# A change to a kernel

A Trainium2 kernel in raw Bass. Each change is traced through the code before it is run; then its result is given, and at the end why.

## The inputs

The reference program's inputs, by name, type and shape:

~~~text
L0_attn_x: float32 [32, 256, 128]
L0_attn_W_qkv: float32 [128, 384]
L0_attn_W_out: float32 [128, 128]
L0_ffn_router_w: float32 [8, 128]
L0_ffn_w1: float32 [128, 1536]
L0_ffn_w2: float32 [1536, 128]
~~~

## The kernel

This version passes the check below. Parts that the changes do not touch are left out, as marked.

~~~python
from contextlib import ExitStack
import numpy as np
import concourse.bass as bass
from concourse import mybir
F32 = mybir.dt.float32
F32R = mybir.dt.float32r
ALU = mybir.AluOpType
ACT = mybir.ActivationFunctionType
AX = mybir.AxisListType
B, T, D = 32, 256, 128
P = 128
RT = T // P
BG = 2
TG = BG * RT
NTOK = TG * P
NG = B // BG
NT = B * RT
HEADS, HD = 16, 8
HALF = HD // 2
WIDTHS = [128] * 4 + [256] * 4
EXP = len(WIDTHS)
WTOT = sum(WIDTHS)
NC = WTOT // P
CQ = NC // TG
STAGE = NC // 2
DVE_LOW = ()
DVE_BEHIND = 5
TOPK = 2
TINY = 1.2e-38
KVW = D + HEADS
ROPE_BASE = 500000.0
EPS = 1e-5
SHIFT = 5
T_FIRST, T_LAST = -3, NG + SHIFT - 1
EXPERT = [e for e, w_ in enumerate(WIDTHS) for _ in range(w_ // P)]
class Step:
    def __init__(self, i, a, c, trips):
        self.i, self.a, self.c, self.trips = i, a, c, trips
    def __add__(self, k):
        return Step(self.i, self.a, self.c + k, self.trips)
    def __sub__(self, k):
        return self + (-k)
    def __mul__(self, k):
        return Step(self.i, self.a * k, self.c * k, self.trips)
    @property
    def last(self):
        return self.c + self.a * (self.trips - 1)
    @property
    def value(self):
        return self.i * self.a + self.c
def first(v):
    return v.c if isinstance(v, Step) else v
def last(v):
    return v.last if isinstance(v, Step) else v
def value(v):
    return v.value if isinstance(v, Step) else v
def due(v):
    assert (first(v) > 0) == (last(v) > 0)
    return first(v) > 0
def live(n):
    return first(n) >= 0 and last(n) < NG
def first_time(stream, n):
    return stream and not isinstance(n, Step) and n == 0
def done(n):
    if last(n) <= 0:
        return 0
    if first(n) >= NG:
        return NG
    assert first(n) >= 0 and last(n) <= NG
    return n
def stages(t):
    ns = [t + 3, t + 2, t + 1, t, t - 1, t - 2]
    ns += [t + 3 - SHIFT, t + 2 - SHIFT, t + 1 - SHIFT, t - SHIFT]
    return tuple((n >= 0) + (n > 0) + (n >= NG) for n in ns)
def runs():
    out = []
    for t in range(T_FIRST, T_LAST + 1, 2):
        kind = (stages(t), stages(t + 1))
        if out and out[-1][2] == kind and kind[0] == kind[1]:
            out[-1][1] += 1
        else:
            out.append([t, 1, kind])
    return [(t, trips) for t, trips, _ in out]
def pipeline(eng, iteration):
    for t0, trips in runs():
        if trips == 1:
            for u in range(2):
                iteration(t0 + u, (t0 + u) % 2)
        else:
            with eng.Fori(0, trips) as i:
                for u in range(2):
                    iteration(Step(i, 2, t0 + u, trips), (t0 + u) % 2)
def constant_columns():
    inv = (1.0 / ROPE_BASE ** (np.arange(0, HD, 2, dtype=np.float32) / np.float32(HD))).astype(np.float32)
    ang = np.arange(T, dtype=np.float32)[:, None] * inv[None, :]
    cos, sin = np.cos(ang).astype(np.float32), np.sin(ang).astype(np.float32)
    col_f = np.arange(D) % HALF
# ... lines 98 to 114 left out
    }
    where, at = {}, 0
    for name, v in parts.items():
        where[name] = (at, at + v.shape[1])
        at += v.shape[1]
    return np.concatenate([np.asarray(v, np.float32) for v in parts.values()], 1), where
CONST, WHERE = constant_columns()
def build(nc, x_in, wqkv, wout, router, w1, w2, const, out, rows):
    ctx = ExitStack()
    with ctx:
        def sb(name, shape, dt=F32):
            return ctx.enter_context(nc.sbuf_tensor(name, shape, dt))
        def sem(name):
            return ctx.enter_context(nc.semaphore(name))
        FFN = ("f1", "f2")
        STREAMS = ("f1", "at", "f2")
# ... lines 131 to 151 left out
        xT = {s: xT for s in STREAMS}
        nx = {"f1": 2, "at": 1, "f2": 2}
        x_hi = {s: [sb(f"x_hi_{s}{u}", [P, NTOK], F32R) for u in range(nx[s])] for s in STREAMS}
        x_lo = {s: [sb(f"x_lo_{s}{u}", [P, NTOK], F32R) for u in range(nx[s])] for s in STREAMS}
# ... lines 156 to 200 left out
        before = cc("before").rearrange("p (a b) -> p a b", a=EXP)
        after = cc("after")
        bank = [ctx.enter_context(nc.psum_tensor(f"bank{i}", [P, 512], F32)) for i in range(8)]
# ... lines 204 to 216 left out
        def per(name, keys):
            return {s: sem(f"s_{name}_{s}") for s in keys}
# ... lines 219 to 249 left out
        s_x = per("x", FFN)
        names = "q qr qa qb xq eq qf kv ka kb v xk ek kf state kvm kvs nd den rden attn at atT y x2".split()
        A = {n: sem(f"s_a_{n}") for n in names}
        RSTEPS = 9
        other = {"f1": "f2", "f2": "f1"}
        off = {"f1": 0, "f2": SHIFT}
        def turns(s, t):
            return done(t + 1 + (1 if s == "f2" else 0) - off[other[s]])
# ... lines 258 to 265 left out
        def _(sp):
# ... lines 267 to 293 left out
                sp.dma_start(g_all[s][:].rearrange("p e t -> p (e t)"), flat).then_inc(s_ga[s], 16)
            def store(n):
                if not live(n):
                    return
                g, final = value(n), value(n + 1)
                sp.wait_ge(s_x["f2"], final)
                sp.sem_inc(s_gate_sp, 1)
                sp.dma_start(o_dram[:, bass.ds(g * BG, BG), :], x_rows[:, bass.ds(g * BG, BG), :]) \
                    .then_inc(s_store, 16)
            def iteration(t, par):
                broadcast("f2", t + 1 - SHIFT)
                broadcast("f1", t + 2)
                store(t - SHIFT)
            for u in range(2):
                load(u, u)
            with sp.Fori(0, NG // 2 - 1) as i:
                for u in range(2):
                    load(Step(i, 2, 2 + u, NG // 2 - 1), u)
            pipeline(sp, iteration)
            sp.wait_ge(s_store, NG * 16)
        @block.tensor
        def _(pe):
            mm = nc.tensor.matmul
            def tp_free(t, pos):
                n = [done(m + (pos > k)) for k, m in
                     enumerate((t + 2, t + 1 - SHIFT, t - 1, t + 2 - SHIFT, t + 2))]
                if due(n[0]):
                    pe.wait_ge(s_ex["f1"], value(n[0]))
                if due(n[1]):
                    pe.wait_ge(s_gr["f2"], value(n[1]))
                if due(n[2]):
                    pe.wait_ge(s_xT["at"], value(n[2]))
                if due(n[3]):
                    pe.wait_ge(s_ex["f2"], value(n[3]))
                if due(n[4]):
                    pe.wait_ge(s_gr["f1"], value(n[4]))
            def transpose(s, n, t, pos):
                if not live(n):
                    return
                pe.wait_ge(s_xn[s], value(n + 1))
                tp_free(t, pos)
                for k in range(TG):
                    i = nc.tensor.transpose(tp[:, k * P:(k + 1) * P], xn[s][:, k, :], ident)
                i.then_inc(s_t[s], 1)
            def weight_rows(s, n, t, pos):
                if not live(n):
                    return
                pe.wait_ge(s_gt[s], value(n + 1))
                tp_free(t, pos)
                for k in range(TG):
                    i = nc.tensor.transpose(tp[0:EXP, k * P:(k + 1) * P], g_tok[s][:, k, :], ident)
                i.then_inc(s_ct[s], 1)
            def logits(s, n):
                if not live(n):
                    return
                pe.wait_ge(s_xT[s], value(n + 1))
                if first_time(s == "f1", n):
                    pe.wait_ge(s_router, 16)
                for k in range(TG):
                    i = mm(tp[:, k * P:(k + 1) * P], xT[s][:, k * P:(k + 1) * P], router_sb[:], start=True, stop=True)
                i.then_inc(s_logit[s], 1)
            def up(s, n, c, u, t):
                if not live(n):
                    return
                if c == 0:
                    pe.wait_ge(s_lo[s], value(n + 1))
                    if first_time(s == "f1", n):
                        pe.wait_ge(s_w1lo, 1)
                if c < 2:
# ... lines 363 to 369 left out
                o = hp[c % 2][:]
                mm(o, w1_hi[:, w], x_hi[s][u][:], start=True, stop=False)
                mm(o, w1_hi[:, w], x_lo[s][u][:], start=False, stop=False)
                mm(o, w1_lo[:, w], x_hi[s][u][:], start=False, stop=True).then_inc(s_p1[s], 1)
            def down(s, n, c):
                if not live(n):
# ... lines 376 to 378 left out
                if c == 0:
                    if due(n):
                        pe.wait_ge(s_x[s], value(n))
                    if first_time(s == "f1", n):
                        pe.wait_ge(s_w2lo, 1)
                o = yp[s][:]
# ... lines 385 to 389 left out
            def back(s, n):
                if not live(n):
                    return
                pe.wait_ge(s_yT[s], value(n + 1))
                for k in range(TG):
                    i = nc.tensor.transpose(yp[s][:, k * D:(k + 1) * D], yT[:, k * P:(k + 1) * P], ident)
                i.then_inc(s_y[s], 1)
            def quarter(s, t, j, par):
                n = t + 1 - off[s]
                u = (par + 1 + off[s]) % 2
                d, m = (s, n) if j == TG - 1 else (other[s], turns(s, t) - 1)
                if d != s and not live(t + (1 if s == "f2" else 0) - off[d]):
                    m = NG
                for k in range(CQ):
                    up(s, n, CQ * j + k, u, t)
                    down(d, m, CQ * ((j + 1) % TG) + k)
            def split_product(o, parts):
                for k, (a, b) in enumerate(parts):
                    i = mm(o, a, b, start=(k == 0), stop=(k == len(parts) - 1))
                return i
            def q_proj(n, rot, o):
                hi, lo = x_hi["at"][0][:], x_lo["at"][0][:]
                return split_product(o, [(wq_hi[:, rot, :], hi), (wq_hi[:, rot, :], lo), (wq_lo[:, rot, :], hi)])
            def q(n):
                if not live(n):
                    return
                pe.wait_ge(s_lo["at"], value(n + 1))
                if first_time(True, n):
                    pe.wait_ge(s_wa_lo, 1)
                if due(n):
                    pe.wait_ge(A["attn"], value(n))
                q_proj(n, 0, a0[:]).then_inc(A["q"], 1)
            def q_rotated(n):
                if not live(n):
                    return
                if due(n):
                    pe.wait_ge(A["atT"], value(n))
                q_proj(n, 1, a1[:]).then_inc(A["qr"], 1)
            def kv(n, b):
                if not live(n):
                    return
                if b == 0:
                    if due(n):
                        pe.wait_ge(A["x2"], value(n))
                else:
                    pe.wait_ge(A["qa"], value(n + 1))
                for r in range(RT):
                    c = slice((b * RT + r) * P, (b * RT + r + 1) * P)
                    hi, lo = x_hi["at"][0][:, c], x_lo["at"][0][:, c]
                    i = split_product((a2, a0)[b][:, r * 2 * D:(r + 1) * 2 * D],
                                      [(hi, wkv_hi[:]), (lo, wkv_hi[:]), (hi, wkv_lo[:])])
                i.then_inc(A["kv"], 1)
            def state(n):
                if not live(n):
                    return
                pe.wait_ge(A["kf"], value(n + 1))
                if first_time(True, n):
                    pe.wait_ge(s_set, 1)
                pe.wait_ge(A["v"], value(n * BG + BG))
                for b in range(BG):
                    for r in range(RT):
                        k = b * RT + r
                        i = mm(a1[:, b * 2 * D:b * 2 * D + D + 1], kf[:, k, :], v_sb[:, k, :],
                               start=(r == 0), stop=(r == RT - 1))
                i.then_inc(A["state"], 1)
            def attend(n):
                if not live(n):
                    return
                pe.wait_ge(A["qf"], value(n + 1))
                pe.wait_ge(A["kvs"], value(n + 1))
                for b in range(BG):
                    for r in range(RT):
                        k = b * RT + r
                        i = mm((a2, a0)[b][:, r * 2 * D:r * 2 * D + KVW], qf[:, k * P:(k + 1) * P],
                               kvm[:, b, :], start=True, stop=True)
                i.then_inc(A["nd"], 1)
            def attn_transpose(n):
                if not live(n):
                    return
                pe.wait_ge(A["attn"], value(n + 1))
                for k in range(TG):
                    i = nc.tensor.transpose(a1[:, k * P:(k + 1) * P], attn[:, k, :], ident)
                i.then_inc(A["at"], 1)
            def out_proj(n):
                if not live(n):
                    return
                pe.wait_ge(A["atT"], value(n + 1))
                if first_time(True, n):
                    pe.wait_ge(s_wout, 16)
                for k in range(TG):
                    i = mm(a2[:, k * D:(k + 1) * D], attnT[:, k * P:(k + 1) * P], wout_sb[:], start=True, stop=True)
                i.then_inc(A["y"], 1)
            pe.wait_ge(s_con, 16)
            def iteration(t, par):
                transpose("f1", t + 2, t, 0)
                quarter("f1", t, 0, par)
                state(t - 2)
                logits("f1", t + 2)
                weight_rows("f2", t + 1 - SHIFT, t, 1)
                quarter("f1", t, 1, par)
                attend(t - 2)
                quarter("f1", t, 2, par)
                transpose("at", t - 1, t, 2)
                quarter("f1", t, 3, par)
                attn_transpose(t - 2)
                back("f2", t - SHIFT)
                transpose("f2", t + 2 - SHIFT, t, 3)
                quarter("f2", t, 0, par)
                out_proj(t - 2)
                q(t - 1)
                logits("f2", t + 2 - SHIFT)
                weight_rows("f1", t + 2, t, 4)
                quarter("f2", t, 1, par)
                q_rotated(t - 1)
                quarter("f2", t, 2, par)
                kv(t - 1, 0)
                kv(t - 1, 1)
                quarter("f2", t, 3, par)
                back("f1", t + 1)
            pipeline(pe, iteration)
        @block.scalar
        def _(act):
            fn = nc.scalar.activation
            act.dma_start(w1_raw, w1).then_inc(s_w1, 16)
            act.dma_start(con[:], const).then_inc(s_con, 16)
            act.wait_ge(s_zero, 1)
            act.dma_start(router_sb[:, 0:EXP], router).then_inc(s_router, 16)
            act.dma_start(w2_raw.rearrange("p (c d) -> p c d", c=NC), w2.rearrange("(c p) d -> p c d", p=P)) \
                .then_inc(s_w2, 16)
            act.dma_start(wqkv_raw, wqkv).then_inc(s_wqkv, 16)
            act.dma_start(wout_sb[:], wout).then_inc(s_wout, 16)
            act.wait_ge(s_w1, 16)
            fn(w1_hi[:], w1_raw, ACT.Copy).then_inc(s_w1hi, 1)
            def norm(s, n):
                if not live(n):
                    return
                act.wait_ge(s_nb[s], value(n + 1))
                if due(n):
                    act.wait_ge(s_t[s], value(n))
                for k in range(TG):
                    tile = x_sb[:, bass.ds(value(n * TG + k), 1), :].rearrange("p a d -> p (a d)")
                    i = fn(xn[s][:, k, :], tile, ACT.Identity, bias=nbias[s][:, k:k + 1], scale=rstd[s][:, k:k + 1])
                i.then_inc(s_xn[s], 1)
            def evacuate_x(s, n, t, pos):
                if not live(n):
                    return
                act.wait_ge(s_t[s], value(n + 1))
                for q, m in (("f1", t + 2), ("at", t - 1), ("f2", t + 2 - SHIFT)):
                    m = done(m + 1 if STREAMS.index(q) < pos else m)
                    if due(m):
                        act.wait_ge(s_lo[q], value(m))
                fn(xT[s][:], tp[:], ACT.Copy).then_inc(s_xT[s], 1)
            def exp_logits(s, n):
                if not live(n):
                    return
                act.wait_ge(s_logit[s], value(n + 1))
                if due(n * RSTEPS):
                    act.wait_ge(s_rt[s], value(n * RSTEPS))
                l = tp[:].rearrange("p (k e) -> p k e", k=TG)[:, :, 0:EXP]
                fn(ex[s][:], l, ACT.Exp, scale=-1.0).then_inc(s_ex[s], 1)
            def rows_of_weights(s, n):
                if not live(n):
                    return
                act.wait_ge(s_ct[s], value(n + 1))
                if due(n):
                    act.wait_ge(s_gd[s], value(n * 16))
                fn(g_row[s][:], tp[0:EXP, :], ACT.Copy).then_inc(s_gr[s], 1)
            def hidden(s, n, j, t):
                if not live(n):
                    return
                for k in range(CQ + 1):
                    if k < CQ:
                        c = CQ * j + k
                        h = hid[:, c % STAGE, :]
                        act.wait_ge(s_z[s], value(n * NC + c + 1))
                        fn(h, h, ACT.Square).then_inc(s_sq[s], 1)
                    if k > 0:
                        c = CQ * j + k - 1
                        if k == 1:
                            m = turns(s, t) * TG + (j + 1 - TG)
                            if due(m):
                                act.wait_ge(s_p2[other[s]], value(m))
                            m = n * TG + (j + 1 - TG)
                            if due(m):
                                act.wait_ge(s_p2[s], value(m))
                        act.wait_ge(s_sq[s], value(n * NC + c + 1))
                        fn(h_hi[:, c, :], hid[:, c % STAGE, :], ACT.Copy).then_inc(s_hhi[s], 1)
            def copy_yT(s, n, t):
                if not live(n):
                    return
                act.wait_ge(s_p2[s], value(n * TG + TG))
                if due(n):
                    act.wait_ge(s_y[s], value(n))
                m = done(t - SHIFT + 1) if s == "f1" else done(t + 1)
                if due(m):
                    act.wait_ge(s_y[other[s]], value(m))
                fn(yT[:], yp[s][:], ACT.Copy).then_inc(s_yT[s], 1)
            def exp_q(n):
                if live(n):
                    act.wait_ge(A["xq"], value(n + 1))
                    fn(eq[:], qa[:], ACT.Exp, bias=minus_one[:, 0:1]).then_inc(A["eq"], 1)
            def exp_k(n):
                if live(n):
                    act.wait_ge(A["xk"], value(n + 1))
                    fn(ek[:], ka[:], ACT.Exp, bias=minus_one[:, 0:1]).then_inc(A["ek"], 1)
            def copy_v(n):
                if not live(n):
                    return
                for b in range(BG):
                    act.wait_ge(A["kb"], value(n * BG + b + 1))
                    if b == 0:
                        if due(n):
                            act.wait_ge(A["state"], value(n))
                    src = (a2, a0)[b][:].rearrange("p (r c) -> p r c", r=RT)[:, :, D:2 * D]
                    fn(v_sb[:, b * RT:(b + 1) * RT, 0:D], src, ACT.Copy).then_inc(A["v"], 1)
            def copy_attnT(n):
                if live(n):
                    act.wait_ge(A["at"], value(n + 1))
                    fn(attnT, a1[:], ACT.Copy).then_inc(A["atT"], 1)
            act.wait_ge(s_pconst, 1)
            def iteration(t, par):
                n1, n2, n2_last = t + 1, t + 1 - SHIFT, t - SHIFT
                evacuate_x("f1", t + 2, t, 0)
                hidden("f2", n2_last, 3, t - 1)
                if first_time(True, t + 2):
                    act.wait_ge(s_w2, 16)
                    fn(w2_hi[:], w2_raw.rearrange("p (c d) -> p c d", c=NC), ACT.Copy).then_inc(s_w2hi, 1)
                norm("at", t - 1)
                exp_logits("f1", t + 2)
                hidden("f1", n1, 0, t)
                rows_of_weights("f2", n2)
                norm("f2", t + 2 - SHIFT)
                hidden("f1", n1, 1, t)
                if not live(t - SHIFT):
                    norm("f1", t + 3)
                evacuate_x("at", t - 1, t, 1)
                copy_yT("f2", n2_last, t)
                hidden("f1", n1, 2, t)
                hidden("f1", n1, 3, t)
                copy_attnT(t - 2)
                evacuate_x("f2", t + 2 - SHIFT, t, 2)
                if live(t - SHIFT):
                    norm("f1", t + 3)
                exp_logits("f2", t + 2 - SHIFT)
                hidden("f2", n2, 0, t)
                rows_of_weights("f1", t + 2)
                hidden("f2", n2, 1, t)
                copy_yT("f1", n1, t)
                hidden("f2", n2, 2, t)
                exp_q(t - 1)
                copy_v(t - 1)
                exp_k(t - 1)
            minus_one = c_mone
            pipeline(act, iteration)
        @block.gpsimd
        def _(pool):
            gp = nc.gpsimd
            gp.memset(router_sb[:], 0.0).then_inc(s_zero, 1)
            gp.memset(c_eps[:], EPS)
            gp.memset(c_mhalf[:], -0.5)
            gp.memset(c_half[:], 0.5)
            gp.memset(c_mone[:], -1.0).then_inc(s_pconst, 1)
            pool.wait_ge(s_pconst, 1)
            def inv_std(s, n):
                if not live(n):
                    return
                pool.wait_ge(s_mv[s], value(n + 1))
                gp.tensor_tensor(ve[s][:], mv[s][:, :, 1], c_eps[:], ALU.add).then_inc(s_ve[s], 1)
                gp.tensor_tensor(nm[s][:], mv[s][:, :, 0], c_mone[:], ALU.mult).then_inc(s_ve[s], 1)
                pool.wait_ge(s_ve[s], value(n * 2 + 2))
                gp.tensor_tensor(rstd[s][:], ve[s][:], c_mhalf[:], ALU.pow).then_inc(s_rstd[s], 1)
                pool.wait_ge(s_rstd[s], value(n + 1))
                gp.tensor_tensor(nbias[s][:], nm[s][:], rstd[s][:], ALU.mult).then_inc(s_nb[s], 1)
            def low_part(s, n, par):
                if not live(n):
                    return
                u = par if nx[s] == 2 else 0
                pool.wait_ge(s_hi[s], value(n + 1))
                gp.tensor_tensor(x_lo[s][u][:], xT[s][:], x_hi[s][u][:].bitcast(F32), ALU.subtract).then_inc(s_lo[s], 1)
            def root_of_weights(s, n):
                if not live(n):
                    return
                pool.wait_ge(s_cw[s], value(n * 3 + 3))
                gp.tensor_tensor(root[s][:], cwt[s][:], c_half[:], ALU.pow).then_inc(s_root[s], 1)
            def hidden_low(s, n, *chunks):
                if not live(n):
                    return
                for c in chunks:
                    if c in DVE_LOW:
                        continue
                    pool.wait_ge(s_hhi[s], value(n * NC + c + 1))
                    gp.tensor_tensor(h_lo[:, c, :], hid[:, c % STAGE, :], h_hi[:, c, :].bitcast(F32), ALU.subtract) \
                        .then_inc(s_hlo["pool"][s], 1)
            def iteration(t, par):
                n1, n2, n2_last = t + 1, t + 1 - SHIFT, t - SHIFT
                hidden_low("f2", n2_last, 9, 10)
                low_part("f1", t + 2, par)
                hidden_low("f2", n2_last, 11)
                if first_time(True, t + 2):
                    pool.wait_ge(s_w2hi, 1)
                    gp.tensor_tensor(w2_lo[:], w2_raw.rearrange("p (c d) -> p c d", c=NC),
                                     w2_hi[:].bitcast(F32), ALU.subtract).then_inc(s_w2lo, 1)
                hidden_low("f1", n1, 0, 1)
                inv_std("f1", t + 3)
                hidden_low("f1", n1, 2, 3, 4, 5, 6, 7)
                low_part("at", t - 1, 0)
                hidden_low("f1", n1, 8)
                root_of_weights("f1", t + 2)
                hidden_low("f1", n1, 9, 10)
                low_part("f2", t + 2 - SHIFT, (par + SHIFT) % 2)
                hidden_low("f1", n1, 11)
                hidden_low("f2", n2, 0, 1, 2, 3)
                inv_std("at", t)
                hidden_low("f2", n2, 4, 5, 6, 7)
                inv_std("f2", t + 3 - SHIFT)
                hidden_low("f2", n2, 8)
                root_of_weights("f2", t + 2 - SHIFT)
            pipeline(pool, iteration)
        @block.vector
        def _(dve):
            v = nc.vector
            v.memset(v_sb[:, :, D:D + 1], 1.0)
            dve.wait_ge(s_con, 16)
            for s in FFN:
                for k in range(TG):
                    i = v.tensor_copy(ahead[s][:, k, :, EXP], after)
            i.then_inc(s_set, 1)
            def split_w1():
                dve.wait_ge(s_w1hi, 1)
                v.tensor_tensor(w1_lo[:], w1_raw, w1_hi[:].bitcast(F32), ALU.subtract).then_inc(s_w1lo, 1)
            def split_attention_weights():
                dve.wait_ge(s_wqkv, 16)
                wq, wkv = wqkv_raw[:, 0:D], wqkv_raw[:, D:3 * D]
                h2 = D // 2
                v.tensor_copy(wq_hi[:, 0, :], wq)
                v.tensor_copy(wq_hi[:, 1, 0:h2], wq[:, h2:D])
                v.tensor_copy(wq_hi[:, 1, h2:D], wq[:, 0:h2])
                v.tensor_copy(wkv_hi[:], wkv).then_inc(s_wa_hi, 1)
                dve.wait_ge(s_wa_hi, 1)
                v.tensor_tensor(wq_lo[:, 0, :], wq, wq_hi[:, 0, :].bitcast(F32), ALU.subtract)
                v.tensor_tensor(wq_lo[:, 1, 0:h2], wq[:, h2:D], wq_hi[:, 1, 0:h2].bitcast(F32), ALU.subtract)
                v.tensor_tensor(wq_lo[:, 1, h2:D], wq[:, 0:h2], wq_hi[:, 1, h2:D].bitcast(F32), ALU.subtract)
                v.tensor_tensor(wkv_lo[:], wkv, wkv_hi[:].bitcast(F32), ALU.subtract).then_inc(s_wa_lo, 1)
            def stats(s, n, par):
                if not live(n):
                    return
                if s == "f1":
                    dve.wait_ge(s_load[par], value(n * 8 + (16 - 8 * par)))
                elif s == "at":
                    dve.wait_ge(s_x["f1"], value(n + 1))
                else:
                    dve.wait_ge(A["x2"], value(n + 1))
                if due(n):
                    dve.wait_ge(s_nb[s], value(n))
                dve.sem_inc(s_gate, 1)
                for k in range(TG):
                    tile = x_sb[:, bass.ds(value(n * TG + k), 1), :].rearrange("p a d -> p (a d)")
                    i = v.bn_stats(bn[s][:, k, :], tile)
                i.then_inc(s_bn[s], 1)
            def mean_variance(s, n):
                if not live(n):
                    return
                dve.wait_ge(s_bn[s], value(n + 1))
                dve.sem_inc(s_gate, 1)
                for k in range(TG):
                    i = v.bn_aggr(mv[s][:, k, :], bn[s][:, k, :])
                i.then_inc(s_mv[s], 1)
            def high_part(s, n, par):
                if not live(n):
                    return
                u = par if nx[s] == 2 else 0
                dve.wait_ge(s_xT[s], value(n + 1))
                v.tensor_copy(x_hi[s][u][:], xT[s][:]).then_inc(s_hi[s], 1)
            def take_sigmoid(s, n, step):
                if not live(n):
                    return
                if step == 0:
                    dve.wait_ge(s_ex[s], value(n + 1))
                    v.tensor_scalar(r1[s][:], ex[s][:], 1.0, None, ALU.add).then_inc(s_rt[s], 1)
                elif step == 1:
                    dve.wait_ge(s_rt[s], value(n * RSTEPS + 1))
                    v.reciprocal(prob[s][:], r1[s][:]).then_inc(s_rt[s], 1)
                elif step == 2:
                    dve.wait_ge(s_rt[s], value(n * RSTEPS + 2))
                    for k in range(TG):
                        i = v.tensor_tensor(geq[s][:, k, :, :],
                                            prob[s][:, k, :].unsqueeze(1).to_broadcast([P, EXP, EXP]),
                                            prob[s][:, k, :].unsqueeze(2).to_broadcast([P, EXP, EXP]), ALU.is_ge)
                    i.then_inc(s_geq[s], 1)
                elif step == 3:
                    dve.wait_ge(s_geq[s], value(n + 1))
                    for k in range(TG):
                        i = v.tensor_tensor(ahead[s][:, k, :, 0:EXP], geq[s][:, k, :, :], before, ALU.mult)
                    i.then_inc(s_ahead[s], 1)
            def pick_two(s, n, step):
                if not live(n):
                    return
                if step == 0:
                    dve.wait_ge(s_ahead[s], value(n + 1))
                    v.reduce_sum(r1[s][:], ahead[s][:], axis=AX.X).then_inc(s_rt[s], 1)
                    for k in range(TG):
                        i = v.reduce_sum(r2[s][:, k, :], ahead[s][:, k, :, 0:EXP].rearrange("p a b -> p b a"),
                                         axis=AX.X)
                    i.then_inc(s_rt[s], 1)
                elif step == 1:
                    dve.wait_ge(s_rt[s], value(n * RSTEPS + 4))
                    v.tensor_tensor(r1[s][:], r1[s][:], r2[s][:], ALU.subtract).then_inc(s_rt[s], 1)
                elif step == 2:
                    dve.wait_ge(s_rt[s], value(n * RSTEPS + 5))
                    for k in range(TOPK):
                        i = v.scalar_tensor_tensor(pick[s][:, k], r1[s][:], float(k), prob[s][:],
                                                   ALU.is_equal, ALU.mult)
                    i.then_inc(s_rt[s], 1)
                elif step == 3:
                    dve.wait_ge(s_rt[s], value(n * RSTEPS + 6))
                    v.reduce_sum(p_top[s][:], pick[s][:], axis=AX.X).then_inc(s_rt[s], 1)
                elif step == 4:
                    dve.wait_ge(s_rt[s], value(n * RSTEPS + 7))
                    v.tensor_tensor(tot[s][:], p_top[s][:, 0], p_top[s][:, 1], ALU.add).then_inc(s_rt[s], 1)
                elif step == 5:
                    dve.wait_ge(s_rt[s], value(n * RSTEPS + 8))
                    v.tensor_scalar(tot[s][:], tot[s][:], 1e-20, 2.0, ALU.add, ALU.mult).then_inc(s_rt[s], 1)
            def weigh_two(s, n, step):
                if not live(n):
                    return
                if step == 0:
                    dve.wait_ge(s_rt[s], value(n * RSTEPS + RSTEPS))
                    v.reciprocal(rtot[s][:], tot[s][:]).then_inc(s_cw[s], 1)
                elif step == 1:
                    dve.wait_ge(s_cw[s], value(n * 3 + 1))
                    v.tensor_tensor(cw[s][:], p_top[s][:], rtot[s][:].unsqueeze(1).to_broadcast([P, TOPK, TG]),
                                    ALU.mult).then_inc(s_cw[s], 1)
                elif step == 2:
                    dve.wait_ge(s_cw[s], value(n * 3 + 2))
                    v.tensor_scalar(cwt[s][:], cw[s][:], TINY, None, ALU.max).then_inc(s_cw[s], 1)
            def spread_roots(s, n, step):
                if not live(n):
                    return
                if step == 0:
                    dve.wait_ge(s_root[s], value(n + 1))
                    v.scalar_tensor_tensor(g_top[s][:], cw[s][:], 0.0, root[s][:], ALU.is_gt, ALU.mult) \
                        .then_inc(s_gm[s], 1)
                elif step == 1:
                    dve.wait_ge(s_gm[s], value(n * 2 + 1))
                    for k in range(TOPK):
                        i = v.scalar_tensor_tensor(pick[s][:, k], r1[s][:], float(k),
                                                   g_top[s][:, k].unsqueeze(2).to_broadcast([P, TG, EXP]),
                                                   ALU.is_equal, ALU.mult)
                    i.then_inc(s_gm[s], 1)
                elif step == 2:
                    dve.wait_ge(s_gm[s], value(n * 2 + 2))
                    if due(n):
                        dve.wait_ge(s_ct[s], value(n))
                    v.tensor_tensor(g_tok[s][:], pick[s][:, 0], pick[s][:, 1], ALU.add).then_inc(s_gt[s], 1)
            def hidden(s, t, c):
                n = t + 1 - off[s]
                if not live(n):
                    return
                if c == 0:
                    dve.wait_ge(s_ga[s], value(n * 16 + 16))
                who, per_group, number = remainder((c - STAGE) % NC)
                back = 1 if c < STAGE else 0
                m = n * per_group + (number - back * per_group)
                if due(m):
                    dve.wait_ge(s_hlo[who][s], value(m))
                m = turns(s, t) * per_group + (number - per_group)
                if back and due(m):
                    dve.wait_ge(s_hlo[who][other[s]], value(m))
                dve.wait_ge(s_p1[s], value(n * NC + c + 1))
                v.scalar_tensor_tensor(hid[:, c % STAGE, :], hp[c % 2][:], 0.0, g_all[s][:, EXPERT[c], :],
                                       ALU.max, ALU.mult).then_inc(s_z[s], 1)
                c -= DVE_BEHIND
                if c in DVE_LOW:
                    dve.wait_ge(s_hhi[s], value(n * NC + c + 1))
                    v.tensor_tensor(h_lo[:, c, :], hid[:, c % STAGE, :], h_hi[:, c, :].bitcast(F32), ALU.subtract) \
                        .then_inc(s_hlo["dve"][s], 1)
            def add_moe(s, n):
                if live(n):
                    dve.wait_ge(s_y[s], value(n + 1))
                    tiles = x_sb[:, bass.ds(value(n * TG), TG), :]
                    v.tensor_tensor(tiles, yp[s][:].rearrange("p (k d) -> p k d", k=TG), tiles, ALU.add) \
                        .then_inc(s_x[s], 1)
            def rope_q_cos(n):
                if live(n):
                    dve.wait_ge(A["q"], value(n + 1))
                    if due(n):
                        dve.wait_ge(A["qf"], value(n))
                    v.tensor_tensor(qa[:], a0[:].rearrange("p (b t) -> p b t", b=BG), cos_q, ALU.mult).then_inc(A["qa"], 1)
            def rope_q_sin(n):
                if not live(n):
                    return
                dve.wait_ge(A["qr"], value(n + 1))
                v.tensor_tensor(qb[:], a1[:].rearrange("p (b t) -> p b t", b=BG), sin_q, ALU.mult).then_inc(A["qb"], 1)
            def rope_q_sum(n):
                if not live(n):
                    return
                dve.wait_ge(A["qb"], value(n + 1))
                v.scalar_tensor_tensor(qa[:], qa[:], 1.0, qb[:], ALU.add, ALU.add).then_inc(A["xq"], 1)
            def q_features(n):
                if live(n):
                    dve.wait_ge(A["eq"], value(n + 1))
                    if due(n):
                        dve.wait_ge(A["nd"], value(n))
                    v.scalar_tensor_tensor(qf[:].rearrange("p (b t) -> p b t", b=BG), eq[:], 1.0, qa[:], ALU.min, ALU.max) \
                        .then_inc(A["qf"], 1)
            def rope_k(n, b):
                if not live(n):
                    return
                dve.wait_ge(A["kv"], value(n * BG + b + 1))
                if b == 0:
                    if due(n):
                        dve.wait_ge(A["kf"], value(n))
                k = (a2, a0)[b][:].rearrange("p (r c) -> p r c", r=RT)[:, :, 0:D]
                tiles = slice(b * RT, (b + 1) * RT)
                v.tensor_tensor(ka[:, tiles, :], k, cos_k, ALU.mult).then_inc(A["ka"], 1)
                swapped = k.rearrange("p r (w c) -> p r w c", w=2)[:, :, ::-1, :]
                v.tensor_tensor(kb[:, tiles, :].rearrange("p r (w c) -> p r w c", w=2), swapped,
                                sin_k.rearrange("p r (w c) -> p r w c", w=2), ALU.mult).then_inc(A["kb"], 1)
            def rope_k_sum(n):
                if live(n):
                    dve.wait_ge(A["kb"], value(n * BG + BG))
                    v.scalar_tensor_tensor(ka[:], ka[:], 1.0, kb[:], ALU.add, ALU.add).then_inc(A["xk"], 1)
            def k_features(n):
                if live(n):
                    dve.wait_ge(A["ek"], value(n + 1))
                    v.scalar_tensor_tensor(kf[:], ek[:], 1.0, ka[:], ALU.min, ALU.max).then_inc(A["kf"], 1)
            def mask_state(n):
                if not live(n):
                    return
                dve.wait_ge(A["state"], value(n + 1))
                st = a1[:].rearrange("p (b c) -> p b c", b=BG)
                v.tensor_tensor(kvm[:, :, 0:D], st[:, :, 0:D], same_head, ALU.mult).then_inc(A["kvm"], 1)
                v.tensor_tensor(kvm[:, :, D:KVW], st[:, :, D:D + 1].to_broadcast([P, BG, HEADS]), in_head, ALU.mult) \
                    .then_inc(A["kvs"], 1)
            def normalise(n, step):
                if not live(n):
                    return
                if step == 0:
                    dve.wait_ge(A["nd"], value(n + 1))
                    for b in range(BG):
                        nd = (a2, a0)[b][:].rearrange("p (r c) -> p r c", r=RT)
                        i = v.tensor_scalar(den[:, b * RT:(b + 1) * RT, :], nd[:, :, D:KVW], 1e-6, None, ALU.max)
                    i.then_inc(A["den"], 1)
                elif step == 1:
                    dve.wait_ge(A["den"], value(n + 1))
                    v.reciprocal(rden[:], den[:]).then_inc(A["rden"], 1)
                elif step == 2:
                    dve.wait_ge(A["rden"], value(n + 1))
                    for b in range(BG):
                        nd = (a2, a0)[b][:].rearrange("p (r c) -> p r c", r=RT)
                        i = v.tensor_tensor(attn[:, b * RT:(b + 1) * RT, :].rearrange("p r (h c) -> p r h c", h=HEADS),
                                            nd[:, :, 0:D].rearrange("p r (h c) -> p r h c", h=HEADS),
                                            rden[:, b * RT:(b + 1) * RT, :].unsqueeze(3)
                                            .to_broadcast([P, RT, HEADS, HD]), ALU.mult)
                    i.then_inc(A["attn"], 1)
            def add_attention(n):
                if live(n):
                    dve.wait_ge(A["y"], value(n + 1))
                    tiles = x_sb[:, bass.ds(value(n * TG), TG), :]
                    v.tensor_tensor(tiles, a2[:].rearrange("p (k d) -> p k d", k=TG), tiles, ALU.add).then_inc(A["x2"], 1)
            def iteration(t, par):
                p2 = (par + SHIFT) % 2
                n1, n2, n2_last = t + 2, t + 2 - SHIFT, t + 1 - SHIFT
                if first_time(True, t + 1):
                    split_attention_weights()
                k_features(t - 2)
                hidden("f1", t, 0)
                high_part("f1", n1, par)
                spread_roots("f2", n2_last, 0)
                hidden("f1", t, 1)
                spread_roots("f2", n2_last, 1)
                hidden("f1", t, 2)
                spread_roots("f2", n2_last, 2)
                add_moe("f1", t)
                hidden("f1", t, 3)
                take_sigmoid("f1", n1, 0)
                stats("f1", t + 3, (par + 1) % 2)
                hidden("f1", t, 4)
                take_sigmoid("f1", n1, 1)
                mean_variance("f1", t + 3)
                if first_time(True, t + 3):
                    split_w1()
                mask_state(t - 2)
                hidden("f1", t, 5)
                take_sigmoid("f1", n1, 2)
                hidden("f1", t, 6)
                take_sigmoid("f1", n1, 3)
                hidden("f1", t, 7)
                normalise(t - 2, 0)
                pick_two("f1", n1, 0)
                hidden("f1", t, 8)
                normalise(t - 2, 1)
                pick_two("f1", n1, 1)
                hidden("f1", t, 9)
                normalise(t - 2, 2)
                pick_two("f1", n1, 2)
                hidden("f1", t, 10)
                high_part("at", t - 1, 0)
                pick_two("f1", n1, 3)
                pick_two("f1", n1, 4)
                hidden("f1", t, 11)
                pick_two("f1", n1, 5)
                weigh_two("f1", n1, 0)
                weigh_two("f1", n1, 1)
                weigh_two("f1", n1, 2)
                hidden("f2", t, 0)
                high_part("f2", n2, p2)
                spread_roots("f1", n1, 0)
                hidden("f2", t, 1)
                spread_roots("f1", n1, 1)
                hidden("f2", t, 2)
                spread_roots("f1", n1, 2)
                add_moe("f2", t - SHIFT)
                hidden("f2", t, 3)
                take_sigmoid("f2", n2, 0)
                rope_q_cos(t - 1)
                hidden("f2", t, 4)
                take_sigmoid("f2", n2, 1)
                stats("at", t, 0)
                hidden("f2", t, 5)
                take_sigmoid("f2", n2, 2)
                mean_variance("at", t)
                hidden("f2", t, 6)
                take_sigmoid("f2", n2, 3)
                add_attention(t - 2)
                hidden("f2", t, 7)
                rope_q_sin(t - 1)
                pick_two("f2", n2, 0)
                hidden("f2", t, 8)
                rope_q_sum(t - 1)
                stats("f2", t + 3 - SHIFT, 0)
                pick_two("f2", n2, 1)
                hidden("f2", t, 9)
                mean_variance("f2", t + 3 - SHIFT)
                pick_two("f2", n2, 2)
                rope_k(t - 1, 0)
                hidden("f2", t, 10)
                pick_two("f2", n2, 3)
                rope_k(t - 1, 1)
                pick_two("f2", n2, 4)
                rope_k_sum(t - 1)
                hidden("f2", t, 11)
                pick_two("f2", n2, 5)
                weigh_two("f2", n2, 0)
                q_features(t - 1)
                weigh_two("f2", n2, 1)
                weigh_two("f2", n2, 2)
            pipeline(dve, iteration)
_INS = ["x", "wqkv", "wout", "router", "w1", "w2", "const"]
def kernel(L0_attn_x, L0_attn_W_qkv, L0_attn_W_out, L0_ffn_router_w, L0_ffn_w1, L0_ffn_w2):
    import concourse.bacc as bacc
    from concourse.bass_utils import run_bass_kernel_spmd
    w = np.asarray(L0_attn_W_qkv).reshape(D, 3, HEADS, 2, HALF)
    qk = w[:, 0:2].transpose(0, 1, 3, 2, 4).reshape(D, 2 * D)
    arrays = {
        "x": np.ascontiguousarray(L0_attn_x),
        "wqkv": np.ascontiguousarray(np.concatenate([qk, w[:, 2].reshape(D, D)], 1)),
        "wout": np.ascontiguousarray(L0_attn_W_out),
        "router": np.ascontiguousarray(np.asarray(L0_ffn_router_w).T),
        "w1": np.ascontiguousarray(L0_ffn_w1),
        "w2": np.ascontiguousarray(L0_ffn_w2),
        "const": CONST,
    }
    nc = bacc.Bacc("TRN2", target_bir_lowering=False, num_devices=1,
                   dynamic_dma_scratch_size=1024)
    aps = [nc.dram_tensor(f"in_{n}", arrays[n].shape, F32, kind="ExternalInput").ap() for n in _INS]
    out = nc.dram_tensor("out_x", (B, T, D), F32, kind="ExternalOutput").ap()
    rows = {s: nc.dram_tensor(f"rows_{s}", (EXP, NTOK), F32).ap() for s in ("f1", "f2")}
    build(nc, *aps, out, rows)
    r = run_bass_kernel_spmd(nc, [{f"in_{n}": arrays[n] for n in _INS}], core_ids=[0])
    return r.results[0]["out_x"]
~~~

## The check

Each version is built for the chip and then run in the instruction-level simulator with its race detector on. The run must end, and the outputs must be finite and agree with the reference within bounds. A version can fail by a data race, a semaphore race, a deadlock, NaN or inf, wrong values, a read of memory that it has not written, or a refusal by the build. The simulator fills memory that was never written with NaN and refuses most reads of bytes that still belong to an earlier tile.

## Change 1, to the kernel above

~~~diff
--- before.py
+++ after.py
@@ -30,7 +30,7 @@
 KVW = D + HEADS
 ROPE_BASE = 500000.0
 EPS = 1e-5
-SHIFT = 5
+SHIFT = 4
 T_FIRST, T_LAST = -3, NG + SHIFT - 1
 EXPERT = [e for e, w_ in enumerate(WIDTHS) for _ in range(w_ // P)]
 class Step:
@@ -69,7 +69,7 @@
     assert first(n) >= 0 and last(n) <= NG
     return n
 def stages(t):
-    ns = [t + 3, t + 2, t + 1, t, t - 1, t - 2]
+    ns = [t + 3, t + 2, t + 1, t, t - 1]
     ns += [t + 3 - SHIFT, t + 2 - SHIFT, t + 1 - SHIFT, t - SHIFT]
     return tuple((n >= 0) + (n > 0) + (n >= NG) for n in ns)
 def runs():
@@ -316,7 +316,7 @@
             mm = nc.tensor.matmul
             def tp_free(t, pos):
                 n = [done(m + (pos > k)) for k, m in
-                     enumerate((t + 2, t + 1 - SHIFT, t - 1, t + 2 - SHIFT, t + 2))]
+                     enumerate((t + 2, t + 1 - SHIFT, t, t + 2 - SHIFT, t + 2))]
                 if due(n[0]):
                     pe.wait_ge(s_ex["f1"], value(n[0]))
                 if due(n[1]):
@@ -483,27 +483,27 @@
             def iteration(t, par):
                 transpose("f1", t + 2, t, 0)
                 quarter("f1", t, 0, par)
-                state(t - 2)
+                state(t - 1)
                 logits("f1", t + 2)
                 weight_rows("f2", t + 1 - SHIFT, t, 1)
                 quarter("f1", t, 1, par)
-                attend(t - 2)
+                attend(t - 1)
                 quarter("f1", t, 2, par)
-                transpose("at", t - 1, t, 2)
+                transpose("at", t, t, 2)
                 quarter("f1", t, 3, par)
-                attn_transpose(t - 2)
+                attn_transpose(t - 1)
                 back("f2", t - SHIFT)
                 transpose("f2", t + 2 - SHIFT, t, 3)
                 quarter("f2", t, 0, par)
-                out_proj(t - 2)
-                q(t - 1)
+                out_proj(t - 1)
+                q(t)
                 logits("f2", t + 2 - SHIFT)
                 weight_rows("f1", t + 2, t, 4)
                 quarter("f2", t, 1, par)
-                q_rotated(t - 1)
+                q_rotated(t)
                 quarter("f2", t, 2, par)
-                kv(t - 1, 0)
-                kv(t - 1, 1)
+                kv(t, 0)
+                kv(t, 1)
                 quarter("f2", t, 3, par)
                 back("f1", t + 1)
             pipeline(pe, iteration)
@@ -534,7 +534,7 @@
                 if not live(n):
                     return
                 act.wait_ge(s_t[s], value(n + 1))
-                for q, m in (("f1", t + 2), ("at", t - 1), ("f2", t + 2 - SHIFT)):
+                for q, m in (("f1", t + 2), ("at", t), ("f2", t + 2 - SHIFT)):
                     m = done(m + 1 if STREAMS.index(q) < pos else m)
                     if due(m):
                         act.wait_ge(s_lo[q], value(m))
@@ -614,19 +614,19 @@
                 if first_time(True, t + 2):
                     act.wait_ge(s_w2, 16)
                     fn(w2_hi[:], w2_raw.rearrange("p (c d) -> p c d", c=NC), ACT.Copy).then_inc(s_w2hi, 1)
-                norm("at", t - 1)
                 exp_logits("f1", t + 2)
                 hidden("f1", n1, 0, t)
                 rows_of_weights("f2", n2)
                 norm("f2", t + 2 - SHIFT)
                 hidden("f1", n1, 1, t)
+                norm("at", t)
                 if not live(t - SHIFT):
                     norm("f1", t + 3)
-                evacuate_x("at", t - 1, t, 1)
+                evacuate_x("at", t, t, 1)
                 copy_yT("f2", n2_last, t)
                 hidden("f1", n1, 2, t)
                 hidden("f1", n1, 3, t)
-                copy_attnT(t - 2)
+                copy_attnT(t - 1)
                 evacuate_x("f2", t + 2 - SHIFT, t, 2)
                 if live(t - SHIFT):
                     norm("f1", t + 3)
@@ -636,9 +636,9 @@
                 hidden("f2", n2, 1, t)
                 copy_yT("f1", n1, t)
                 hidden("f2", n2, 2, t)
-                exp_q(t - 1)
-                copy_v(t - 1)
-                exp_k(t - 1)
+                exp_q(t)
+                copy_v(t)
+                exp_k(t)
             minus_one = c_mone
             pipeline(act, iteration)
         @block.gpsimd
@@ -689,18 +689,18 @@
                     pool.wait_ge(s_w2hi, 1)
                     gp.tensor_tensor(w2_lo[:], w2_raw.rearrange("p (c d) -> p c d", c=NC),
                                      w2_hi[:].bitcast(F32), ALU.subtract).then_inc(s_w2lo, 1)
-                hidden_low("f1", n1, 0, 1)
+                hidden_low("f1", n1, 0, 1, 2, 3)
+                inv_std("at", t)
+                hidden_low("f1", n1, 4, 5, 6)
                 inv_std("f1", t + 3)
-                hidden_low("f1", n1, 2, 3, 4, 5, 6, 7)
-                low_part("at", t - 1, 0)
+                hidden_low("f1", n1, 7)
+                low_part("at", t, 0)
                 hidden_low("f1", n1, 8)
                 root_of_weights("f1", t + 2)
                 hidden_low("f1", n1, 9, 10)
                 low_part("f2", t + 2 - SHIFT, (par + SHIFT) % 2)
                 hidden_low("f1", n1, 11)
-                hidden_low("f2", n2, 0, 1, 2, 3)
-                inv_std("at", t)
-                hidden_low("f2", n2, 4, 5, 6, 7)
+                hidden_low("f2", n2, 0, 1, 2, 3, 4, 5, 6, 7)
                 inv_std("f2", t + 3 - SHIFT)
                 hidden_low("f2", n2, 8)
                 root_of_weights("f2", t + 2 - SHIFT)
@@ -952,7 +952,7 @@
                 n1, n2, n2_last = t + 2, t + 2 - SHIFT, t + 1 - SHIFT
                 if first_time(True, t + 1):
                     split_attention_weights()
-                k_features(t - 2)
+                k_features(t - 1)
                 hidden("f1", t, 0)
                 high_part("f1", n1, par)
                 spread_roots("f2", n2_last, 0)
@@ -963,28 +963,30 @@
                 add_moe("f1", t)
                 hidden("f1", t, 3)
                 take_sigmoid("f1", n1, 0)
-                stats("f1", t + 3, (par + 1) % 2)
+                stats("at", t, 0)
                 hidden("f1", t, 4)
                 take_sigmoid("f1", n1, 1)
-                mean_variance("f1", t + 3)
-                if first_time(True, t + 3):
-                    split_w1()
-                mask_state(t - 2)
+                mean_variance("at", t)
+                mask_state(t - 1)
                 hidden("f1", t, 5)
                 take_sigmoid("f1", n1, 2)
                 hidden("f1", t, 6)
                 take_sigmoid("f1", n1, 3)
+                stats("f1", t + 3, (par + 1) % 2)
                 hidden("f1", t, 7)
-                normalise(t - 2, 0)
+                mean_variance("f1", t + 3)
+                if first_time(True, t + 3):
+                    split_w1()
+                normalise(t - 1, 0)
                 pick_two("f1", n1, 0)
                 hidden("f1", t, 8)
-                normalise(t - 2, 1)
+                normalise(t - 1, 1)
                 pick_two("f1", n1, 1)
                 hidden("f1", t, 9)
-                normalise(t - 2, 2)
+                normalise(t - 1, 2)
                 pick_two("f1", n1, 2)
                 hidden("f1", t, 10)
-                high_part("at", t - 1, 0)
+                high_part("at", t, 0)
                 pick_two("f1", n1, 3)
                 pick_two("f1", n1, 4)
                 hidden("f1", t, 11)
@@ -1002,36 +1004,34 @@
                 add_moe("f2", t - SHIFT)
                 hidden("f2", t, 3)
                 take_sigmoid("f2", n2, 0)
-                rope_q_cos(t - 1)
+                rope_q_cos(t)
                 hidden("f2", t, 4)
                 take_sigmoid("f2", n2, 1)
-                stats("at", t, 0)
                 hidden("f2", t, 5)
                 take_sigmoid("f2", n2, 2)
-                mean_variance("at", t)
                 hidden("f2", t, 6)
                 take_sigmoid("f2", n2, 3)
-                add_attention(t - 2)
+                add_attention(t - 1)
                 hidden("f2", t, 7)
-                rope_q_sin(t - 1)
+                rope_q_sin(t)
                 pick_two("f2", n2, 0)
                 hidden("f2", t, 8)
-                rope_q_sum(t - 1)
+                rope_q_sum(t)
                 stats("f2", t + 3 - SHIFT, 0)
                 pick_two("f2", n2, 1)
                 hidden("f2", t, 9)
                 mean_variance("f2", t + 3 - SHIFT)
                 pick_two("f2", n2, 2)
-                rope_k(t - 1, 0)
+                rope_k(t, 0)
                 hidden("f2", t, 10)
                 pick_two("f2", n2, 3)
-                rope_k(t - 1, 1)
+                rope_k(t, 1)
                 pick_two("f2", n2, 4)
-                rope_k_sum(t - 1)
+                rope_k_sum(t)
                 hidden("f2", t, 11)
                 pick_two("f2", n2, 5)
                 weigh_two("f2", n2, 0)
-                q_features(t - 1)
+                q_features(t)
                 weigh_two("f2", n2, 1)
                 weigh_two("f2", n2, 2)
             pipeline(dve, iteration)
~~~

### Trace

1. The diff in order.
   - `SHIFT` 5 to 4: `T_LAST` becomes 19, and every f2 index moves one group forward.
   - `stages`: the entry `t - 2` is dropped from the first list.
   - `tp_free`: wait index 2 becomes `t` (`s_xT["at"]`, bank `tp`).
   - PE: all attention work moves one group on (`a0`, `a1`, `a2`, `tp`).
   - ACT `evacuate_x`: the at index becomes `t` (`xT`, `s_lo`).
   - ACT iteration: `norm("at", t)` moves behind `hidden("f1", n1, 1, t)`; the other attention calls shift.
   - Pool: `inv_std("at", t)` goes behind f1 chunk 3; `inv_std("f1", t + 3)` goes behind f1 chunks 4, 5, 6; the f2 chunks 0-7 are joined.
   - DVE: `stats`/`mean_variance` of at and f1 change places, `split_w1` moves with f1, and attention calls shift by one.

2. Constants. `WTOT` = 512 + 1024 = 1536, so `NC` = 12, `TG` = 4, `CQ` = 3, `STAGE` = 6, `NG` = 16. ACT's `hidden(s, n, j, t)` covers chunks 3j to 3j+2. Its loop runs k = 0..3, and every one of its own h_hi copies is finished within the call, so j=1 issues `s_hhi` for chunks 3, 4, 5 and j=2 for 6, 7, 8.

3. Does an odd iteration count break the pairs? t runs -3 to 19, 23 values, while `range(T_FIRST, T_LAST + 1, 2)` makes pairs ending with (19, 20). At t = 20, f2's indices are 17 and 16 in the PE's quarter and elsewhere, all at or above `NG` or otherwise not live. In `quarter`, `not live(t + ... - off[d])` sets m = `NG`. The extra iteration does nothing.

4. Does `stages` still see every threshold? The indices used run t+3 to t-4. With SHIFT 4 the second list gives t-1, t-2, t-3, t-4, so t-2 is present. Thresholds are passed from t = -3 to 4 and from t = 13 to 20, which leaves pairs (5,6) to (11,12), one loop of 4 trips. Within it `done` gets first > 0 and last at most 15. The assertions hold.

5. Does f2's x_hi/x_lo parity still match? PE uses u = (par + 1 + 4) % 2 for n = t - 3, the parity of n. Pool and DVE use (par + 4) % 2 for n = t - 2, again the parity of n. They agree.

6. Are `tp` and `xT` still guarded? Order on `tp` in one iteration: f1, f2 rows, at, f2, f1 rows. For position 2 the waits are ex f1 t+3, gr f2 t-2, xT at t, ex f2 t-2, gr f1 t+2; each is the last earlier user's count. `evacuate_x("at", t, t, 1)` waits lo f1 at t+3, lo at at t and lo f2 at t-2. PE issues the at transpose after f1's logits, so `s_t["at"]` covers that reader of `xT`; the Trainium skill states that matmuls start and complete in program order. Closed.

7. Is data in time for attention of group t? `add_moe("f1", t)` sits after `hidden("f1", t, 2)` on DVE and increments `s_x["f1"]`; `stats("at", t, 0)` follows it and waits `s_x["f1"]` at n+1. `add_attention(t - 1)` precedes `stats("f2", t - 1, 0)`, which waits `A["x2"]`. Both in order.

8. Does the new place of `norm("at", t)` meet its producer? ACT reaches it after h_hi chunks 0-5 of n1. Pool must pass `hidden_low` 0, 1, 2, 3 and then `inv_std("at", t)`. Chunk 3 needs `s_hhi["f1"]` at n1·12+4, issued by ACT in `hidden("f1", n1, 1, t)`, before `norm("at", t)`. DVE's `mean_variance("at", t)` sits behind chunk 4, fed by earlier PE work. Satisfied.

9. Does the new place of `inv_std("f1", t + 3)` meet its consumer? There are two positions for the consumer. With `live(t - SHIFT)`, `norm("f1", t + 3)` comes after `hidden("f1", n1, 3, t)`, so chunk 6's h_hi is already issued. In the steady loop, t = 5: Pool needs chunk 6, ACT issues it in j=2, and norm comes later. No cycle there.

10. The other position, for t < 4: `if not live(t - SHIFT): norm("f1", t + 3)` stands after `hidden("f1", n1, 1, t)` and before `hidden("f1", n1, 2, t)`. At t = -3, n1 = -2 is not live, so Pool's `hidden_low` returns at once and `inv_std("f1", 0)` runs. At t = -2, n1 = -1, likewise for group 1.

11. At t = -1: n1 = 0 is live, t + 3 = 2 is live, t - SHIFT = -5 is not. ACT does chunks 0-5 of group 0, skips `norm("at", -1)`, and then in `norm("f1", 2)` executes `act.wait_ge(s_nb[s], value(n + 1))`, that is `s_nb["f1"]` >= 3. The only increments are one per `inv_std("f1", n)`: groups 0 and 1 have brought it to 2. The third stands on Pool behind `hidden_low("f1", n1, 4, 5, 6)`.

12. Pool's chunk 6 executes `pool.wait_ge(s_hhi[s], value(n * NC + c + 1))` = 0·12 + 7 = 7; `DVE_LOW` is empty, so nothing is skipped. By then ACT has issued `s_hhi["f1"]` six times (chunks 0-5). The seventh comes from `hidden("f1", 0, 2, -1)`, behind the waiting norm in ACT's queue. ACT waits for Pool's `s_nb`, Pool waits for ACT's `s_hhi`. Can another engine supply either? `s_nb` is incremented only in `inv_std`, and `s_hhi` only in ACT's `hidden`. The Trainium skill states that these engines' queues are strict FIFO and that each has its own instruction stream, so neither wait can be overtaken. The cycle is closed.

13. Could the former order have had the same cycle? There Pool did chunks 0 and 1, then `inv_std("f1", t + 3)`, and ACT had those h_hi values from j=0. The removed order carried the solution; the new one holds chunk 6 in front.

14. DVE at the same t: `mean_variance("f1", 2)` now follows `hidden("f1", -1, 7)`, the chunk 7 of group 0. It waits on `s_hlo` for chunk 1, which Pool does, and on `s_p1` for chunk 8 of the count, from PE. That does not need ACT's j=2, so DVE alone would not add a second cycle. `split_w1` at t = -3 still precedes the first `up`, at t = -1.

15. Forecast. Indexing, parity, `tp` and `xT` ordering all close. The ACT/Pool cycle at t = -1 occurs on every schedule, before any output is stored, and no earlier race shows in the printed lines. The run is expected to stop with the two engines waiting for each other. The omitted lines cannot supply either increment in question unless they touch `s_nb` or `s_hhi`, which are attributed above to printed functions.

Verdict before the run: it deadlocks (chance of passing: 3 in 100).

### Result

The version deadlocked.

~~~text
DeadlockException: Deadlock detected!
simulate(): machine quiescent with 20 timeline(s) still parked — deadlock:
  core 0 I-108: parked on SemWait { wait: SyncWait { sync_type: semaphore, id: 170, ant_name: Some("s_gr_f1"), wait_mode: sem_ge_imm, wait_value: Some(2), wait_reg: None }, receive_overhead_ns: 0 }
  core 0 I-3705: parked on SemWait { wait: SyncWait { sync_type: semaphore, id: 132, ant_name: Some("s_nb_f1"), wait_mode: sem_ge_imm, wait_value: Some(3), wait_reg: None }, receive_overhead_ns: 4 }
  core 0 I-503: parked on SemWait { wait: SyncWait { sync_type: semaphore, id: 166, ant_name: Some("s_gt_f1"), wait_mode: sem_ge_imm, wait_value: Some(2), wait_reg: None }, receive_overhead_ns: 12 }
  core 0 I-5778: parked on SemWait { wait: SyncWait { sync_type: semaphore, id: 182, ant_name: Some("s_hhi_f1"), wait_mode: sem_ge_imm, wait_value: Some(7), wait_reg: None }, receive_overhead_ns: 35 }
[cut]
~~~

## Trying a fix

Steps 11 and 12 found it: `s_nb_f1` parked at 3 is ACT's `norm("f1", 2)`, and `s_hhi_f1` parked at 7 is Pool's chunk 6. Group 2's `inv_std` must precede chunk 6, as ACT has issued only chunks 0-5. The message is cut after four waits.

~~~diff
--- before.py
+++ after.py
@@ -692,7 +692,7 @@
                 hidden_low("f1", n1, 0, 1, 2, 3)
                 inv_std("at", t)
-                hidden_low("f1", n1, 4, 5, 6)
+                hidden_low("f1", n1, 4, 5)
                 inv_std("f1", t + 3)
-                hidden_low("f1", n1, 7)
+                hidden_low("f1", n1, 6, 7)
                 low_part("at", t, 0)
                 hidden_low("f1", n1, 8)
~~~

Chunks 4 and 5 need `s_hhi` at most 6, which ACT supplies before its early norm. `inv_std` then needs `mean_variance` behind DVE chunk 7, which needs Pool chunk 1 and PE's up product, neither behind that norm. Chunk order and increment counts stay the same. The new hold is Pool waiting for DVE before chunk 6; no printed wait closes it into a cycle. The remaining risk is a race in the shifted attention that the deadlock hid. Chance of passing: 86 in 100.

The patched version passed the check.

The run confirms that the cycle is gone; the patched version was not run on a chip. The patch cures the fault and gives up only the place of `inv_std("f1", t + 3)`, now one chunk earlier. "must precede chunk 6" holds only while the early norm stays ahead of `hidden("f1", n1, 2, t)`; moving that norm is another mend. "at most 6" fits group 0 only; "needs Pool chunk 1" guesses at `remainder`, and "PE's up product" rests on lines 363 to 369 of `up`, which are also left out.

## Why change 1 failed

The rule that decides the case is in-order issue: ScalarE and GpSimdE have strict FIFO queues, as the Trainium skill states, so neither engine can reach the increment that stands behind its own wait. In the kernel before the change the early norm was the same, but `inv_std("f1", t + 3)` stood after chunks 0 and 1, whose `s_hhi` ACT had already given. A chip would hang too (not run).

The trace in hindsight. The forecast was right, and by the real cause. Steps 10 to 12 decided it.

Step 1 is false in "`stats`/`mean_variance` of at and f1 change places". The at pair takes f1's former places after f1 chunks 3 and 4, but the f1 pair goes behind f1 chunks 6 and 7, not to at's former places among the f2 chunks. The error did not touch the finding.

Step 14's "waits on `s_hlo` for chunk 1" rests on `remainder`, which is left out. The patched version, which passed, settles the doubts of steps 3 to 8 for the simulator only. The trace named no second fault, and the run showed none.

To carry over. When a producer is moved later on one in-order engine, list each wait now ahead of it and compare it with what the consumer's engine issues before its own wait, in every conditional placement of that consumer. Here the placement used only in the warm-up iterations closed the cycle, while in the steady loop the printed order holds no such cycle (step 9); the failing version never reached that loop.
